# A change to a kernel

A Trainium2 kernel in Tile for eight cores. Each change is traced through the code before it is run; then its result is given, and at the end why.

## The reference

~~~python
import numpy as np
import jax
import jax.numpy as jnp
def _softmax(x, axis=-1):
    return jax.nn.softmax(x, axis=axis)
def _gelu(x):
    return jax.nn.gelu(x, approximate=True)
def _silu(x):
    return jax.nn.silu(x)
def _sigmoid(x):
    return jax.nn.sigmoid(x)
def _layernorm(x, axis=-1, eps=1e-05):
    m = jnp.mean(x, axis=axis, keepdims=True)
    v = jnp.var(x, axis=axis, keepdims=True)
    return (x - m) / jnp.sqrt(v + eps)
def _scatter_add(tgt, idx, src, axis=0):
    return tgt.at[idx].add(src)
def _segment_sum(src, seg, n):
    return jax.ops.segment_sum(src, seg, n)
kernel_name = 'mk_prb_d1_jaxref_r8_989fe9'
def setup_float32(seed: int=0):
    np.random.seed(seed)
    _w = jnp.asarray
    def _L0_attn_setup():
        import jax, jax.numpy as jnp
        import numpy as np
        H = 16
        TOPK_RATIO = 0.05
        LN_EPS = 1e-05
        def _layernorm(t, gamma, beta):
            mu = t.mean(-1, keepdims=True)
            var = t.var(-1, keepdims=True)
            return (t - mu) * jax.lax.rsqrt(var + LN_EPS) * gamma + beta
        key = jax.random.key(0)
        ks = jax.random.split(key, 4)
        B, N, C = (2, 256, 128)
        x = jax.random.normal(ks[0], (B, N, C), dtype=jnp.float32)
        Wqkv = jax.random.normal(ks[1], (3 * C, C), dtype=jnp.float32) * (1.0 / np.sqrt(C))
        Wproj = jax.random.normal(ks[2], (C, C), dtype=jnp.float32) * (1.0 / np.sqrt(C))
        return {'x': x, 'Wqkv': Wqkv, 'bqkv': jnp.zeros((3 * C,), jnp.float32), 'q_gamma': jnp.ones((C // H,), jnp.float32), 'q_beta': jnp.zeros((C // H,), jnp.float32), 'k_gamma': jnp.ones((C // H,), jnp.float32), 'k_beta': jnp.zeros((C // H,), jnp.float32), 'alpha': jnp.full((H,), 0.5, jnp.float32), 'Wproj': Wproj, 'bproj': jnp.zeros((C,), jnp.float32)}
    _L0_attn_in = _L0_attn_setup()
    def _L0_ffn_setup():
        import jax, jax.numpy as jnp
        import numpy as np
        NUM_OPS, B, T, D = (8, 8, 64, 128)
        key = jax.random.key(0)
        k1, k2, k3, k4 = jax.random.split(key, 4)
        x = jax.random.normal(k1, (B, T, D), dtype=jnp.float32)
        W = jax.random.normal(k2, (NUM_OPS, D, D), dtype=jnp.float32) * 0.02
        b = jnp.zeros((NUM_OPS, D), dtype=jnp.float32)
        logits = 0.001 * jax.random.normal(k3, (NUM_OPS,), dtype=jnp.float32)
        u = jax.random.uniform(k4, (NUM_OPS,), dtype=jnp.float32, minval=1e-06, maxval=1.0 - 1e-06)
        return {'x': x, 'W': W, 'b': b, 'logits': logits, 'u': u}
    _L0_ffn_in = _L0_ffn_setup()
    _d = {'L0_attn_x': _L0_attn_in['x'], 'L0_attn_Wqkv': _L0_attn_in['Wqkv'], 'L0_attn_bqkv': _L0_attn_in['bqkv'], 'L0_attn_q_gamma': _L0_attn_in['q_gamma'], 'L0_attn_q_beta': _L0_attn_in['q_beta'], 'L0_attn_k_gamma': _L0_attn_in['k_gamma'], 'L0_attn_k_beta': _L0_attn_in['k_beta'], 'L0_attn_alpha': _L0_attn_in['alpha'], 'L0_attn_Wproj': _L0_attn_in['Wproj'], 'L0_attn_bproj': _L0_attn_in['bproj'], 'L0_ffn_W': _L0_ffn_in['W'], 'L0_ffn_b': _L0_ffn_in['b'], 'L0_ffn_logits': _L0_ffn_in['logits'], 'L0_ffn_u': _L0_ffn_in['u']}
    _x0 = _d['L0_attn_x']
    _d['L0_attn_x'] = jax.random.normal(jax.random.fold_in(jax.random.key(0), 1), (32, 256, 128), dtype=_x0.dtype)
    del _x0
    return _d
def reference_float32(L0_attn_x, L0_attn_Wqkv, L0_attn_bqkv, L0_attn_q_gamma, L0_attn_q_beta, L0_attn_k_gamma, L0_attn_k_beta, L0_attn_alpha, L0_attn_Wproj, L0_attn_bproj, L0_ffn_W, L0_ffn_b, L0_ffn_logits, L0_ffn_u):
    def _L0_attn_ref(x, Wqkv, bqkv, q_gamma, q_beta, k_gamma, k_beta, alpha, Wproj, bproj):
        import jax, jax.numpy as jnp
        import numpy as np
        H = 16
        TOPK_RATIO = 0.05
        LN_EPS = 1e-05
        def _layernorm(t, gamma, beta):
            mu = t.mean(-1, keepdims=True)
            var = t.var(-1, keepdims=True)
            return (t - mu) * jax.lax.rsqrt(var + LN_EPS) * gamma + beta
        B, N, C = x.shape
        D = C // H
        qkv = (x @ Wqkv.T + bqkv).reshape(B, N, 3, H, D).transpose(2, 0, 3, 1, 4)
        q, k, v = (qkv[0], qkv[1], qkv[2])
        q = _layernorm(q, q_gamma, q_beta)
        k = _layernorm(k, k_gamma, k_beta)
        scores = jnp.einsum('bhnd,bhmd->bhnm', q, k) / jnp.sqrt(jnp.float32(D))
        aw = jax.nn.softmax(scores, axis=-1)
        topk = max(1, int(N * TOPK_RATIO))
        kth = jax.lax.top_k(aw, topk)[0][..., -1:]
        mask = (aw >= kth).astype(aw.dtype)
        aws = aw * mask
        aws = aws / (aws.sum(-1, keepdims=True) + 1e-08)
        o_s = jnp.einsum('bhnm,bhmd->bhnd', aws, v)
        qf = jax.nn.softmax(q, axis=-1)
        kf = jax.nn.softmax(k, axis=-1)
        kv = jnp.einsum('bhnd,bhne->bhde', kf, v)
        z = jnp.einsum('bhnd,bhd->bhn', qf, kf.sum(axis=2))
        o_l = jnp.einsum('bhnd,bhde->bhne', qf, kv) / (z[..., None] + 1e-06)
        a = jax.nn.sigmoid(alpha).reshape(1, H, 1, 1)
        o = (a * o_s + (1.0 - a) * o_l).transpose(0, 2, 1, 3).reshape(B, N, C)
        return o @ Wproj.T + bproj
    def _L0_ffn_ref(x, W, b, logits, u):
        import jax, jax.numpy as jnp
        import numpy as np
        NUM_OPS, B, T, D = (8, 8, 64, 128)
        gumbel = -jnp.log(-jnp.log(u))
        idx = jnp.argmax(jax.nn.log_softmax(logits) + gumbel)
        out = jnp.einsum('btd,de->bte', x, W[idx]) + b[idx]
        return out
    x = L0_attn_x
    xn = _layernorm(x, axis=-1)
    x = x + _L0_attn_ref(xn, L0_attn_Wqkv, L0_attn_bqkv, L0_attn_q_gamma, L0_attn_q_beta, L0_attn_k_gamma, L0_attn_k_beta, L0_attn_alpha, L0_attn_Wproj, L0_attn_bproj) + _L0_ffn_ref(xn, L0_ffn_W, L0_ffn_b, L0_ffn_logits, L0_ffn_u)
    return x
_drawn_inputs = setup_float32
def setup_float32(seed=0):
    import zlib
    import numpy as np
    out = dict(_drawn_inputs(seed))
    spreads = {'L0_attn_bqkv': (0.0, 0.1),
     'L0_attn_q_gamma': (1.0, 0.2),
     'L0_attn_q_beta': (0.0, 0.1),
     'L0_attn_k_gamma': (1.0, 0.2),
     'L0_attn_k_beta': (0.0, 0.8),
     'L0_attn_alpha': (0.5, 0.6),
     'L0_attn_bproj': (0.0, 0.1),
     'L0_ffn_b': (0.0, 0.1)}
    factors = {}
    for name, (base, spread) in spreads.items():
        noise = np.random.default_rng([zlib.crc32(name.encode()), seed]).standard_normal(out[name].shape)
        drawn = base * np.exp(spread * noise) if base else spread * noise
        out[name] = jnp.asarray(drawn.astype(out[name].dtype))
    for name, factor in factors.items():
        out[name] = (out[name] * factor).astype(out[name].dtype)
    return out
def setup_inputs():
    return {k: jnp.asarray(v).astype(jnp.bfloat16) for k, v in setup_float32(0).items()}
def reference(**inputs):
    out = reference_float32(**{k: v.astype(jnp.float32) for k, v in inputs.items()})
    return jax.tree.map(lambda v: v.astype(jnp.bfloat16), out)
~~~

## The kernel

This version passes the check below.

~~~python
import numpy as np
import ml_dtypes
import concourse.bass as bass
from concourse import mybir
F32, F16, BF16, F32R = mybir.dt.float32, mybir.dt.float16, mybir.dt.bfloat16, mybir.dt.float32r
ALU = mybir.AluOpType
AF = mybir.ActivationFunctionType
AX = mybir.AxisListType
NB = 4
SCALE = 1.0 / float(np.sqrt(8.0))
EPS = 1e-5
def input_shard_spec():
    return {"L0_attn_x": (("core_a", "core_b", "hbm"), None, None)}
def kernel(tc, ins, outs):
    nc = tc.nc
    V, A, G, T, S = nc.vector, nc.scalar, nc.gpsimd, nc.tensor, nc.sync
    x, out = ins["L0_attn_x"], outs[0]
    blk = (np.arange(128)[:, None] // 8 == np.arange(128)[None, :] // 8).astype(np.float32)
    eye = np.eye(128, dtype=np.float32)
    sel = np.zeros((128, 4, 128), np.float32)
    for g in range(4):
        for j in range(4):
            for d in range(8):
                sel[32 * g + 8 * j + d, j, 32 * g + d] = 1.0
    one_rows = np.zeros((128, 1), np.float32)
    for g in range(4):
        one_rows[32 * g + 8:32 * g + 11] = 1.0
    c16 = nc.inline_tensor(np.concatenate([eye, eye - blk / 8, blk], 1).astype(np.float16), name="c16")
    cs16 = nc.inline_tensor(sel.reshape(128, 512).astype(np.float16), name="cs16")
    c32 = nc.inline_tensor(np.concatenate([one_rows, np.tile(np.arange(8, dtype=np.float32), (128, 1))], 1), name="c32")
    pad = np.zeros((128, 3, 4, 32), np.float32)
    for j in range(4):
        for a, val in enumerate((1.0, 2e-8, 1e-8)):
            pad[:, a, j, 8 * j:8 * j + 8] = val
    cbf = nc.inline_tensor(pad.reshape(128, 384).astype(ml_dtypes.bfloat16), name="cbf")
    with (
        tc.sbuf_pool(name="const", bufs=1) as cp,
        tc.sbuf_pool(name="batch", bufs=2) as bp,
        tc.sbuf_pool(name="work", bufs=4) as wp,
        tc.psum_pool(name="ps", bufs=1) as pp,
    ):
        xts = [cp.tile([128, 2, 128], BF16, name=f"xt{b}") for b in range(NB)]
        S.dma_start(out=xts[0][:], in_=x[0].rearrange("(p t) c -> p t c", t=2))
        wq = cp.tile([128, 3, 128], BF16, name="wq")
        A.dma_start(out=wq[:], in_=ins["L0_attn_Wqkv"].rearrange("(s o) c -> o s c", s=3))
        k16 = cp.tile([128, 3, 128], F16, name="k16")
        S.dma_start(out=k16[:], in_=c16[:, :].rearrange("p (a b) -> p a b", a=3))
        ident, cmat, bmask = k16[:, 0, :], k16[:, 1, :], k16[:, 2, :]
        A.preload_act_table_set("natural_log_exp_and_others")
        rw = cp.tile([1, 640], BF16, name="rw")
        off, o = {}, 0
        for nm in ("L0_attn_bqkv", "L0_attn_q_gamma", "L0_attn_k_gamma", "L0_attn_q_beta", "L0_attn_k_beta",
                   "L0_attn_alpha", "L0_attn_bproj", "L0_ffn_logits", "L0_ffn_u"):
            n = ins[nm].shape[0]
            off[nm] = (o, n)
            o += n
        def row(nm, lo=0, n=None):
            a, m = off[nm]
            return rw[0:1, a + lo:a + lo + (m if n is None else n)]
        def load_row(eng, nm):
            eng.dma_start(out=row(nm), in_=ins[nm][:].unsqueeze(0))
        load_row(S, "L0_attn_bqkv")
        bavg = cp.tile([128, 128], F32R, name="bavg")
        A.activation(bavg[:], bmask, AF.Copy, scale=0.125)
        kc32 = cp.tile([128, 9], F32, name="kc32")
        for nm in ("L0_attn_k_gamma", "L0_attn_k_beta", "L0_attn_q_gamma", "L0_attn_q_beta"):
            load_row(S, nm)
        S.dma_start(out=kc32[:], in_=c32[:, :])
        onerow, iota = kc32[:, 0:1], kc32[:, 1:9]
        ksel = cp.tile([128, 4, 128], F16, name="ksel")
        S.dma_start(out=ksel[:], in_=cs16[:, :].rearrange("p (j c) -> p j c", j=4))
        S.dma_start(out=xts[1][:], in_=x[1].rearrange("(p t) c -> p t c", t=2))
        wp_ = cp.tile([128, 128], BF16, name="wp_")
        S.dma_start(out=wp_[:], in_=ins["L0_attn_Wproj"][:, :])
        load_row(S, "L0_attn_alpha")
        onesp = cp.tile([128, 3, 4, 32], BF16, name="onesp")
        S.dma_start(out=onesp[:], in_=cbf[:, :].rearrange("p (a j c) -> p a j c", a=3, j=4))
        for nm in ("L0_ffn_logits", "L0_ffn_u", "L0_attn_bproj"):
            load_row(S, nm)
        wb = cp.tile([128, 8, 128], BF16, name="wb")
        S.dma_start(out=wb[:], in_=ins["L0_ffn_W"].rearrange("n d e -> d n e"))
        fb = cp.tile([8, 128], BF16, name="fb")
        S.dma_start(out=fb[:], in_=ins["L0_ffn_b"][:, :])
        for b in range(2, NB):
            S.dma_start(out=xts[b][:], in_=x[b].rearrange("(p t) c -> p t c", t=2))
        epst = cp.tile([128, 1], F32, name="epst")
        V.memset(epst[:], EPS)
        ones = cp.tile([1, 128], BF16, name="ones")
        V.memset(ones[:], 1.0)
        KP = [cp.tile([128, 4, 256], F16, name=f"KP{b}") for b in range(NB)]
        QP = [cp.tile([128, 4, 256], F16, name=f"QP{b}") for b in range(NB)]
        QTM = [cp.tile([128, 2, 4, 4, 32], F16, name=f"QTM{b}") for b in range(2)]
        VP = [cp.tile([128, 2, 16, 32], BF16, name=f"VP{b}") for b in range(2)]
        VS = [cp.tile([128, 2, 132], BF16, name=f"VS{b}") for b in range(2)]
        for b in range(2):
            G.memset(QTM[b][:], 0.0)
            G.memset(VP[b][:], 0.0)
            G.memset(VS[b][:], 1.0)
        pw = pp.tile([128, 512], F32, name="pw", tag="st", bufs=2)
        T.matmul(pw[:, 0:128], lhsT=wq[:, 0, :], rhs=cmat, start=True, stop=True)
        T.matmul(pw[:, 128:256], lhsT=wq[:, 1, :], rhs=cmat, start=True, stop=True)
        T.matmul(pw[:, 256:384], lhsT=wq[:, 2, :], rhs=ident, start=True, stop=True)
        pc = pp.tile([128, 16], F32, name="pc", tag="st", bufs=2)
        for i in range(2):
            T.matmul(pc[:, i:i + 1], lhsT=row("L0_attn_bqkv", 128 * i, 128), rhs=ones[0:1, 0:1], start=True, stop=True)
        wqk = cp.tile([128, 256], F16, name="wqk")
        A.copy(out=wqk[:], in_=pw[:, 0:256])
        bqk = cp.tile([128, 2], BF16, name="bqk")
        A.copy(out=bqk[:], in_=pc[:, 0:2])
        T.matmul(pc[:, 8:10], lhsT=cmat, rhs=bqk[:], start=True, stop=True)
        bqc = cp.tile([128, 2], F32, name="bqc")
        wv = cp.tile([128, 128], BF16, name="wv")
        gb = cp.tile([128, 4], F32, name="gb")
        def more_consts():
            A.copy(out=bqc[:], in_=pc[:, 8:10])
            rx = cp.tile([1, 4, 16, 8], BF16, name="rx")
            V.tensor_copy(rx[:], row("L0_attn_q_gamma", 0, 32).rearrange("p (i d) -> p i d", i=4).unsqueeze(2).to_broadcast([1, 4, 16, 8]))
            for i in range(4):
                T.matmul(pc[:, 2 + i:3 + i], lhsT=rx[0:1, i].rearrange("p a d -> p (a d)"), rhs=ones[0:1, 0:1], start=True, stop=True)
            V.tensor_copy(gb[:], pc[:, 2:6])
            A.copy(out=wv[:], in_=pw[:, 256:384])
        late = {}
        def late_consts():
            pw2 = pp.tile([128, 512], F32, name="ms", tag="ms", bufs=2)
            T.matmul(pw2[:, 0:128], lhsT=wp_[:], rhs=ident, start=True, stop=True)
            wpt = cp.tile([128, 128], BF16, name="wpt")
            A.copy(out=wpt[:], in_=pw2[:, 0:128])
            yield
            al = cp.tile([128, 6], F32, name="al")
            pa = pp.tile([128, 32], F32, name="pa", tag="ms", bufs=2)
            ax = cp.tile([1, 16, 8], BF16, name="ax")
            G.tensor_copy(ax[:], row("L0_attn_alpha").unsqueeze(2).to_broadcast([1, 16, 8]))
            T.matmul(pa[:, 0:1], lhsT=ax[:].rearrange("p a d -> p (a d)"), rhs=ones[0:1, 0:1], start=True, stop=True)
            T.matmul(pa[:, 8:16], lhsT=ones[:], rhs=row("L0_ffn_logits"), start=True, stop=True)
            T.matmul(pa[:, 16:24], lhsT=ones[:], rhs=row("L0_ffn_u"), start=True, stop=True)
            lu = cp.tile([128, 2, 8], F32, name="lu")
            A.copy(out=lu[:].rearrange("p a b -> p (a b)"), in_=pa[:, 8:24])
            alb = cp.tile([128, 1], F32, name="alb")
            A.copy(out=alb[:], in_=pa[:, 0:1])
            A.activation(al[:, 0:1], alb[:], AF.Abs)
            A.activation(al[:, 1:2], al[:, 0:1], AF.Exp, scale=-1.0)
            A.activation(al[:, 2:3], alb[:], AF.Sign)
            yield
            V.tensor_scalar(al[:, 1:2], al[:, 1:2], 1.0, None, op0=ALU.add)
            V.reciprocal(al[:, 3:4], al[:, 1:2])
            V.tensor_scalar(al[:, 3:4], al[:, 3:4], -0.5, None, op0=ALU.add)
            V.tensor_tensor(al[:, 3:4], al[:, 3:4], al[:, 2:3], op=ALU.mult)
            V.tensor_scalar(al[:, 4:5], al[:, 3:4], 0.5, None, op0=ALU.add)
            V.tensor_scalar(al[:, 5:6], al[:, 3:4], -1.0, 0.5, op0=ALU.mult, op1=ALU.add)
            late.update(wpt=wpt, a=al[:, 4:5], na=al[:, 5:6])
            yield
            lm = cp.tile([128, 8], F32, name="lm")
            V.max(out=lm[:], in_=lu[:, 0, :])
            el = cp.tile([128, 8], F32, name="el")
            A.activation(el[:], lu[:, 0, :], AF.Exp, bias=lm[:, 0:1], scale=-1.0)
            lnu = cp.tile([128, 8], F32, name="lnu")
            A.activation(lnu[:], lu[:, 1, :], AF.Ln)
            yield
            sc = cp.tile([128, 8], F32, name="sc")
            V.tensor_tensor(sc[:], el[:], lnu[:], op=ALU.mult)
            sm = cp.tile([128, 8], F32, name="sm")
            V.max(out=sm[:], in_=sc[:])
            si = cp.tile([128, 8], mybir.dt.uint32, name="si")
            V.max_index(out=si[:], in_max=sm[:], in_values=sc[:])
            sif = cp.tile([128, 1], F32, name="sif")
            V.tensor_copy(sif[:], si[:, 0:1])
            oh = cp.tile([128, 8], F32, name="oh")
            V.tensor_scalar(oh[:], iota, sif[:], None, op0=ALU.is_equal)
            oh16 = cp.tile([128, 8], F16, name="oh16")
            V.tensor_scalar(oh16[:], iota, sif[:], None, op0=ALU.is_equal)
            yield
            po = pp.tile([8, 128], F16, name="po", tag="ms", bufs=2)
            T.transpose(po[:], oh16[:], ident)
            ohT = cp.tile([8, 128], BF16, name="ohT")
            A.copy(out=ohT[:], in_=po[:])
            wsel = cp.tile([128, 128], F32, name="wsel")
            wtmp = cp.tile([128, 128], F32, name="wtmp")
            G.tensor_scalar(wsel[:], wb[:, 0, :], oh[:, 0:1], 1.0, op0=ALU.mult, op1=ALU.mult)
            for i in range(1, 8):
                yield
                G.tensor_scalar(wtmp[:], wb[:, i, :], oh[:, i:i + 1], 1.0, op0=ALU.mult, op1=ALU.mult)
                G.tensor_tensor(wsel[:], wsel[:], wtmp[:], op=ALU.add)
            wf = cp.tile([128, 128], BF16, name="wf")
            G.tensor_copy(wf[:], wsel[:])
            late.update(wf=wf, ohT=ohT)
        st = {}
        every = [cp.tile([128, 8, 256], BF16, name=f"every{b}") for b in range(NB)]
        def prologue(b):
            s = st[b] = {}
            xt = xts[b]
            E0 = b == 0
            bs = bp.tile([128, 2, 6], F32, name="bs")
            mv = bp.tile([128, 2, 2], F32, name="mv")
            for t in range(2):
                V.bn_stats(out=bs[:, t, :], in_=xt[:, t, :])
            for t in range(2):
                V.bn_aggr(out=mv[:, t, :], in_=bs[:, t, :])
            yield
            rs = bp.tile([128, 2], F32, name="rs")
            A.activation(rs[:], mv[:, :, 1], AF.Ln, bias=epst[:])
            A.activation(rs[:], rs[:], AF.Exp, scale=-0.5)
            yield
            nm = bp.tile([128, 2], F32, name="nm")
            V.scalar_tensor_tensor(nm[:], mv[:, :, 0], -1.0, rs[:], op0=ALU.mult, op1=ALU.mult)
            xn = bp.tile([128, 2, 128], F16, name="xn")
            for t in range(2):
                V.tensor_scalar(xn[:, t, :], xt[:, t, :], rs[:, t:t + 1], nm[:, t:t + 1], op0=ALU.mult, op1=ALU.add)
            yield
            pt = pp.tile([128, 2, 128], F16, name="pt", tag="ms", bufs=2)
            xnT = s["xnT"] = bp.tile([128, 256], F16, name="xnT", bufs=4)
            for t in range(2):
                T.transpose(pt[:, t, :], xn[:, t, :], ident)
            A.copy(out=xnT[:], in_=pt[:])
            yield
            pq = pp.tile([128, 2, 256], F32, name="pq", tag="ms", bufs=2)
            sq = bp.tile([128, 2, 256], F32R, name="sq")
            for i in (1, 0):
                T.matmul(pq[:, i, :], lhsT=wqk[:, 128 * i:128 * i + 128], rhs=xnT[:], start=True, stop=True)
            for i in (1, 0):
                A.activation(sq[:, i, :], pq[:, i, :], AF.Square, bias=bqc[:, i:i + 1])
            yield
            rq = bp.tile([128, 2, 256], F32, name="rq")
            pv = pp.tile([128, 2, 256], F32, name="pv", tag="ms", bufs=2)
            for i in (1, 0):
                T.matmul(pv[:, i, :], lhsT=bavg[:], rhs=sq[:, i, :], start=True, stop=True)
            if E0:
                for i in (1, 0):
                    A.activation(rq[:, i, :], pv[:, i, :], AF.Ln, bias=epst[:])
                    A.activation(rq[:, i, :], rq[:, i, :], AF.Exp, scale=-0.5)
            else:
                A.activation(rq[:], pv[:], AF.Ln, bias=epst[:])
                A.activation(rq[:], rq[:], AF.Exp, scale=-0.5)
            yield
            yield
            qn = bp.tile([128, 2, 256], F32, name="qn")
            qk = bp.tile([128, 2, 256], F16, name="qk")
            for i in (1, 0):
                V.scalar_tensor_tensor(qn[:, i, :], pq[:, i, :], bqc[:, i:i + 1], rq[:, i, :], op0=ALU.add, op1=ALU.mult)
                (V if E0 else G).tensor_scalar(qk[:, i, :], qn[:, i, :], gb[:, i:i + 1], gb[:, 2 + i:3 + i], op0=ALU.mult, op1=ALU.add)
            yield
            def pad_out(i, jj):
                pz = pp.tile([128, 2, 256], F32, name="pz", tag="ms", bufs=2)
                for j2 in range(2):
                    T.matmul(pz[:, j2, :], lhsT=ksel[:, 2 * jj + j2, :], rhs=qk[:, i, :], start=True, stop=True)
                dst = (KP if i else QP)[b][:, 2 * jj:2 * jj + 2, :]
                if i:
                    A.activation(dst, pz[:], AF.Identity, bias=onerow)
                elif E0 and jj == 0:
                    V.tensor_copy(dst, pz[:])
                else:
                    A.copy(out=dst, in_=pz[:])
            if E0:
                pad_out(1, 0)
                pad_out(0, 0)
                yield
                pad_out(1, 1)
                pad_out(0, 1)
            else:
                pad_out(1, 0)
                pad_out(1, 1)
                yield
                pad_out(0, 0)
                pad_out(0, 1)
            yield
            ptk = pp.tile([128, 2, 2, 128], F16, name="ptk", tag="ms", bufs=2)
            for t in range(2):
                for i in range(2):
                    T.transpose(ptk[:, t, i, :], qk[:, i, 128 * t:128 * t + 128], ident)
            qtm = QTM[b % 2]
            for t in range(2):
                A.copy(out=qtm[:, t, :, :, 0:8].rearrange("p j g d -> p g j d"),
                       in_=ptk[:, t, 0, :].rearrange("p (g j d) -> p g j d", g=4, j=4))
            yield
            mx = bp.tile([128, 64], F32, name="mx")
            tk = ptk[:].rearrange("p t i (h d) -> p (t i h) d", d=8)
            V.tensor_reduce(mx[:], tk, axis=AX.X, op=ALU.max)
            ls = bp.tile([128, 64, 8], F16, name="ls")
            V.tensor_tensor(ls[:], tk, mx[:].unsqueeze(2).to_broadcast([128, 64, 8]), op=ALU.subtract)
            pvv = pp.tile([128, 2, 128], F32, name="pvv", tag="ms", bufs=2)
            for t in range(2):
                T.matmul(pvv[:, t, :], lhsT=xnT[:, 128 * t:128 * t + 128], rhs=wv[:], start=True, stop=False)
                T.matmul(pvv[:, t, :], lhsT=ones[:], rhs=row("L0_attn_bqkv", 256, 128), start=False, stop=True)
            vs, vp = VS[b % 2], VP[b % 2]
            A.copy(out=vs[:, :, 0:128], in_=pvv[:])
            yield
            ex = bp.tile([128, 2, 2, 128], F16, name="ex")
            A.activation(ex[:], ls[:].rearrange("p (t i h) d -> p t i (h d)", t=2, i=2), AF.Exp)
            for t in range(2):
                a = vp[:, t]
                dst = bass.AP(a.tensor, a.offset, [list(a.ap[0]), [128, 4], [40, 4], [1, 8]])
                G.tensor_copy(dst, vs[:, t, 0:128].rearrange("p (g j d) -> p g j d", g=4, j=4))
            yield
            sk = bp.tile([128, 2, 16], F32, name="sk")
            V.tensor_reduce(sk[:], ex[:, :, 1, :].rearrange("p t (h d) -> p t h d", d=8), axis=AX.X, op=ALU.add)
            V.reciprocal(sk[:], sk[:])
            kf = bp.tile([128, 2, 16, 8], F16, name="kf")
            for t in range(2):
                G.tensor_tensor(kf[:, t], ex[:, t, 1, :].rearrange("p (h d) -> p h d", d=8),
                                sk[:, t, :].unsqueeze(2).to_broadcast([128, 16, 8]), op=ALU.mult)
            pe = pp.tile([128, 2, 128], F16, name="pe", tag="ms", bufs=2)
            for t in range(2):
                T.transpose(pe[:, t, :], ex[:, t, 0, :], ident)
            eqT = bp.tile([128, 256], F16, name="eqT")
            A.copy(out=eqT[:], in_=pe[:])
            yield
            pkv = pp.tile([128, 132], F32, name="pkv", tag="ms", bufs=2)
            for t in range(2):
                T.matmul(pkv[:, 0:129], lhsT=kf[:, t].rearrange("p h d -> p (h d)"), rhs=vs[:, t, 0:129], start=(t == 0), stop=(t == 1))
            yield
            kvb = bp.tile([128, 128], BF16, name="kvb")
            ks = bp.tile([128, 1], F32, name="ks")
            ksb = bp.tile([128, 128], F16, name="ksb")
            V.tensor_scalar(ks[:], pkv[:, 128:129], 1e-6, None, op0=ALU.add)
            V.tensor_tensor(kvb[:], pkv[:, 0:128], bmask, op=ALU.mult)
            V.tensor_scalar(ksb[:], bmask, ks[:], None, op0=ALU.mult)
            yield
            pl = pp.tile([128, 2, 256], F32, name="pl", tag="ms", bufs=2)
            T.matmul(pl[:, 0, :], lhsT=kvb[:], rhs=eqT[:], start=True, stop=True)
            T.matmul(pl[:, 1, :], lhsT=ksb[:], rhs=eqT[:], start=True, stop=True)
            rl = bp.tile([128, 256], F32, name="rl")
            A.activation(rl[:], pl[:, 1, :], AF.Ln)
            A.activation(rl[:], rl[:], AF.Exp, scale=-1.0)
            yield
            ol = s["ol"] = bp.tile([128, 256], F32, name="ol", bufs=3)
            V.scalar_tensor_tensor(ol[:], pl[:, 0, :], late["na"], rl[:], op0=ALU.mult, op1=ALU.mult)
        U = {}
        NU = 4 * NB
        NH = 4 * NU
        def scores(n):
            u, g = divmod(n, 4)
            b, j = divmod(u, 4)
            qp, kp = QP[b], KP[b]
            if g == 0:
                U[u] = dict(m8=wp.tile([128, 2, 4, 16], F32, name="m8"), es={})
            ps = U[u]["ps", g] = pp.tile([128, 2, 256], F32, name="sc", tag="sc", bufs=2)
            for t in range(2):
                T.matmul(ps[:, t, :], lhsT=qp[32 * g:32 * g + 8, j, 128 * t:128 * t + 128],
                         rhs=kp[32 * g:32 * g + 8, j, :], start=True, stop=True)
                yield
        def topk(n):
            u, g = divmod(n, 4)
            ps, m8 = U[u].pop(("ps", g)), U[u]["m8"]
            s2 = wp.tile([128, 2, 256], F32, name="s2")
            for t in range(2):
                V.max(out=m8[:, t, g, 0:8], in_=ps[:, t, :])
            for t in range(2):
                V.match_replace(out=s2[:, t, :], in_to_replace=m8[:, t, g, 0:8], in_values=ps[:, t, :], imm_value=-3.0e38)
            for t in range(2):
                V.max(out=m8[:, t, g, 8:16], in_=s2[:, t, :])
        def stats(u, g0=0, g1=4, eng=None):
            eng = eng or G
            b, j = divmod(u, 4)
            m8, qtm = U[u]["m8"], QTM[b % 2]
            v1, v12, v13 = m8[:, :, g0:g1, 0], m8[:, :, g0:g1, 11], m8[:, :, g0:g1, 12]
            q8, q9, q10 = (qtm[:, :, j, g0:g1, r] for r in (8, 9, 10))
            mg = wp.tile([128, 2, g1 - g0], F32, name="mg")
            A.activation(mg[:], v1, AF.Abs, scale=4e-6)
            eng.tensor_scalar(q8, v1, -1.0, 1.0, op0=ALU.mult, op1=ALU.mult)
            w = wp.tile([128, 2, g1 - g0], F32, name="w")
            eng.tensor_tensor(w[:], v12, v13, op=ALU.add)
            eng.tensor_scalar(w[:], w[:], -0.5, 0.0, op0=ALU.mult, op1=ALU.add)
            eng.tensor_tensor(w[:], w[:], mg[:], op=ALU.add)
            eng.tensor_tensor(w[:], w[:], q8, op=ALU.subtract)
            eng.tensor_copy(q9, w[:])
            eng.tensor_tensor(q10, w[:], q9, op=ALU.subtract)
        def stats_t(u, g0=0, g1=4):
            b, j = divmod(u, 4)
            qtm = QTM[b % 2]
            lo, hi = 32 * g0, 32 * g1
            pqa = pp.tile([128, 2, 128], F16, name="pqa", tag="pqa", bufs=1)
            for t in range(2):
                T.transpose(pqa[lo:hi, t, :], qtm[:, t, j, g0:g1].rearrange("p g r -> p (g r)"), ident)
            if g0 == 0:
                U[u]["qa"] = wp.tile([128, 256], F16, name="qa", bufs=3)
            A.copy(out=U[u]["qa"][lo:hi, :], in_=pqa[lo:hi].rearrange("p t n -> p (t n)"))
        def wexp(n):
            u, g = divmod(n, 4)
            b, j = divmod(u, 4)
            kp, qa = KP[b], U[u]["qa"]
            pE = pp.tile([128, 2, 256], F32, name="st", tag="st", bufs=2)
            for mh in range(2):
                T.matmul(pE[:, mh, :], lhsT=kp[32 * g:32 * g + 9, j, 128 * mh:128 * mh + 128],
                         rhs=qa[32 * g:32 * g + 9, :], start=True, stop=True)
                yield
            e = wp.tile([128, 2, 256], F16, name="e", bufs=16)
            A.activation(e[:], pE[:], AF.Exp, scale=SCALE)
            U[u]["es"][g] = [e]
        def wsel_(n, on_dve):
            u, g = divmod(n, 4)
            b, j = divmod(u, 4)
            kp, qa = KP[b], U[u]["qa"]
            pT = pp.tile([128, 2, 256], F32, name="st", tag="st", bufs=2)
            for mh in range(2):
                T.matmul(pT[:, mh, :], lhsT=kp[32 * g:32 * g + 11, j, 128 * mh:128 * mh + 128],
                         rhs=qa[32 * g:32 * g + 11, :], start=True, stop=True)
                yield
            em = wp.tile([128, 2, 256], F16, name="em", bufs=12)
            e = U[u]["es"][g][0]
            if on_dve:
                V.scalar_tensor_tensor(em[:], pT[:], 0.0, e[:], op0=ALU.is_ge, op1=ALU.mult)
            else:
                sg = wp.tile([128, 2, 256], F16, name="sg", bufs=6)
                A.activation(sg[:], pT[:], AF.Sign)
                G.tensor_tensor(em[:], e[:], sg[:], op=ALU.mult)
            U[u]["es"][g] += [em, on_dve]
        def interleave(*gens):
            gens = list(gens)
            while gens:
                for gen in list(gens):
                    if next(gen, 1) is not None:
                        gens.remove(gen)
        def av_mm(u, mh, heads=range(4)):
            b, j = divmod(u, 4)
            if "av" not in st[b]:
                st[b]["av"] = pp.tile([128, 2, 256], F32, name="av", tag="av", bufs=1)
            av, es = st[b]["av"], U[u]["es"]
            both = (("v", 0, 0), ("v", 1, 0), (0, 0, 1), (0, 1, 1), (1, 0, 1))
            kept = (("v", 1, 0), (0, 1, 1), (2, 0, 1))
            for k in range(5):
                for g in heads:
                    plan = kept if es[g][2] else both
                    if k >= len(plan):
                        continue
                    which, src, slot = plan[k]
                    lhsT = VP[b % 2][:, mh, 4 * g + j, :] if which == "v" else onesp[:, which, j, :]
                    last = j == 3 and mh == 1 and (k == len(plan) - 1 or (slot == 0 and plan[k + 1][2] == 1))
                    T.matmul(av[32 * g:32 * g + 32, slot, :], lhsT=lhsT, rhs=es[g][src][:, mh, :],
                             start=(j == 0 and mh == 0 and k == 0), stop=last, skip_group_check=True)
        def epilogue(b, cc):
            s = st[b]
            av = s["av"]
            tail = b == NB - 1
            pf = pp.tile([128, 2, 128], F32, name="pf", tag="pqa", bufs=1)
            def proj_pre():
                for t in range(2):
                    T.matmul(pf[:, t, :], lhsT=s["xnT"][:, 128 * t:128 * t + 128], rhs=late["wf"][:], start=(t == 0), stop=False, skip_group_check=True)
                    T.matmul(pf[:, t, :], lhsT=ident, rhs=xts[b][:, t, :], start=False, stop=False, skip_group_check=True)
                    T.matmul(pf[:, t, :], lhsT=late["ohT"][:], rhs=fb[:], start=False, stop=False, skip_group_check=True)
                    T.matmul(pf[:, t, :], lhsT=ones[:], rhs=row("L0_attn_bproj"), start=False, stop=False, skip_group_check=True)
            if tail:
                proj_pre()
                yield
            rd = bp.tile([128, 256], F32, name="rd")
            A.activation(rd[:], av[:, 1, :], AF.Ln)
            A.activation(rd[:], rd[:], AF.Exp, scale=-1.0)
            yield
            o1 = bp.tile([128, 256], F32, name="o1")
            V.scalar_tensor_tensor(o1[:], av[:, 0, :], late["a"], rd[:], op0=ALU.mult, op1=ALU.mult)
            oT = bp.tile([128, 256], BF16, name="oT")
            (V if tail else G).tensor_tensor(oT[:], o1[:], s["ol"][:], op=ALU.add)
            yield
            if not tail:
                proj_pre()
            for t in range(2):
                T.matmul(pf[:, t, :], lhsT=oT[:, 128 * t:128 * t + 128], rhs=late["wpt"][:], start=False, stop=True, skip_group_check=True)
            fin = bp.tile([128, 2, 128], BF16, name="fin")
            A.copy(out=fin[:], in_=pf[:])
            cc.remote_dma_broadcast_einops(every[b][:], fin[:].rearrange("p t c -> p (t c)"), remote_sem=cc.sems[b], repeat="R p f -> S p R f")
            cc.wait_inc(cc.sems[b], 16, acquire=[every[b][:]])
            S.dma_start(out=out.rearrange("(r b) (p t) c -> b p r (t c)", b=NB, t=2)[b], in_=every[b][:])
        LU = NU - 1
        ND = 4 * LU - 3
        e_at, t_at = {}, {}
        for n in range(4 * LU - 4):
            e_at.setdefault(n + 6, []).append(n)
            t_at.setdefault(n + 8, []).append(n)
        n0 = 4 * LU - 4
        e_at.setdefault(n0 + 6, []).extend([n0, n0 + 1])
        e_at.setdefault(n0 + 7, []).extend([n0 + 2, n0 + 3])
        t_at.setdefault(n0 + 7, []).append(n0)
        with (
            tc.manual_schedule(),
            tc.collective(replica_groups=[list(range(8))], shared_outs=[e[:] for e in every], sems=NB) as cc,
        ):
            pro0 = prologue(0)
            for k in range(9):
                next(pro0)
                if k == 3:
                    more_consts()
            gens = [pro0, late_consts()]
            interleave(scores(0))
            for i in range(NH):
                u, g = divmod(i, 4)
                work = [scores(i + 1)] if i + 1 < NH else []
                es, ts = e_at.get(i, []), t_at.get(i, [])
                interleave(*work, *[wexp(n) for n in es[:1]], *[wsel_(n, False) for n in ts[:1]])
                interleave(*[wexp(n) for n in es[1:]])
                interleave(*[wsel_(n, False) for n in ts[1:]])
                topk(i)
                if g == 0 and u:
                    stats(u - 1)
                if g == 1 and u:
                    stats_t(u - 1)
                if u == LU and g == 1:
                    stats(u, 0, 2)
                k = i - 13
                if k >= 0 and k % 4 in (0, 1):
                    av_mm(k // 4, k % 4)
                    if k % 16 == 13:
                        gens.append(epilogue(k // 16, cc))
                        continue
                if i % 16 == 2 and i // 16 + 1 < NB:
                    gens.append(prologue(i // 16 + 1))
                for gen in list(gens):
                    for _ in range(2 if i < 4 else 1):
                        if next(gen, 1) is not None:
                            gens.remove(gen)
                            break
            for gen in gens:
                for _ in gen:
                    pass
            stats(LU, 2, 4, V)
            av_mm(LU - 2, 0)
            av_mm(LU - 2, 1)
            stats_t(LU, 0, 2)
            for n in (n0 + 1, n0 + 2, n0 + 3):
                interleave(wsel_(n, True))
            interleave(wexp(n0 + 4))
            interleave(wsel_(n0 + 4, True))
            stats_t(LU, 2, 4)
            interleave(wexp(n0 + 5))
            interleave(wsel_(n0 + 5, True))
            av_mm(LU - 1, 0)
            av_mm(LU - 1, 1)
            epi = epilogue(NB - 1, cc)
            next(epi)
            for n in (n0 + 6, n0 + 7):
                interleave(wexp(n))
                interleave(wsel_(n, True))
            for hs in ((0, 1), (2, 3)):
                for mh in range(2):
                    av_mm(LU, mh, hs)
            for _ in epi:
                pass
~~~

## The check

Each version is built for the chip and then run in the instruction-level simulator with its race detector on. The run must end, and the outputs must be finite and agree with the reference within bounds. A version can fail by a data race, a semaphore race, a deadlock, NaN or inf, wrong values, a read of memory that it has not written, or a refusal by the build. The simulator fills memory that was never written with NaN and refuses most reads of bytes that still belong to an earlier tile. Tile gives a tile its slot at its first write; tiles of one tag take their slots in the order in which the code first writes them, while other ready work may be reordered; a deadlock over slots is found when the kernel is built. The race detector takes semaphore waits and drains, with what follows from them, as order. Queue order serves between TensorE's matmuls and transposes, except in the row-tile case below; on another engine it does not order a compute instruction's write after an earlier compute instruction's read, whatever the distance. It also counts as data races, when nothing orders them, two engines on one PSUM bank and 32-partition quadrant, reads included; two matmuls from different row tiles of one tiling mode into one bank and quadrant; and two Pool instructions in which different Q7 cores both read or both write the same 16 partitions, the cores being counted from each operand's start partition. A wait on an engine's compute instruction covers its earlier compute instructions. Most reads of SBUF or PSUM bytes last written under another tensor's name are refused, padding included.

## Change 1, to the kernel above

~~~diff
--- before.py
+++ after.py
@@ -22,11 +22,14 @@
         for j in range(4):
             for d in range(8):
                 sel[32 * g + 8 * j + d, j, 32 * g + d] = 1.0
+    selq = sel.copy()
+    for g in range(4):
+        selq[:, :, 32 * g + 16:32 * g + 24] = sel[:, :, 32 * g:32 * g + 8]
     one_rows = np.zeros((128, 1), np.float32)
     for g in range(4):
         one_rows[32 * g + 8:32 * g + 11] = 1.0
     c16 = nc.inline_tensor(np.concatenate([eye, eye - blk / 8, blk], 1).astype(np.float16), name="c16")
-    cs16 = nc.inline_tensor(sel.reshape(128, 512).astype(np.float16), name="cs16")
+    cs16 = nc.inline_tensor(np.stack([sel, selq], 1).reshape(128, 1024).astype(np.float16), name="cs16")
     c32 = nc.inline_tensor(np.concatenate([one_rows, np.tile(np.arange(8, dtype=np.float32), (128, 1))], 1), name="c32")
     pad = np.zeros((128, 3, 4, 32), np.float32)
     for j in range(4):
@@ -67,8 +70,8 @@
             load_row(S, nm)
         S.dma_start(out=kc32[:], in_=c32[:, :])
         onerow, iota = kc32[:, 0:1], kc32[:, 1:9]
-        ksel = cp.tile([128, 4, 128], F16, name="ksel")
-        S.dma_start(out=ksel[:], in_=cs16[:, :].rearrange("p (j c) -> p j c", j=4))
+        ksel = cp.tile([128, 2, 4, 128], F16, name="ksel")
+        S.dma_start(out=ksel[:], in_=cs16[:, :].rearrange("p (a j c) -> p a j c", a=2, j=4))
         S.dma_start(out=xts[1][:], in_=x[1].rearrange("(p t) c -> p t c", t=2))
         wp_ = cp.tile([128, 128], BF16, name="wp_")
         S.dma_start(out=wp_[:], in_=ins["L0_attn_Wproj"][:, :])
@@ -92,7 +95,22 @@
         QTM = [cp.tile([128, 2, 4, 4, 32], F16, name=f"QTM{b}") for b in range(2)]
         VP = [cp.tile([128, 2, 16, 32], BF16, name=f"VP{b}") for b in range(2)]
         VS = [cp.tile([128, 2, 132], BF16, name=f"VS{b}") for b in range(2)]
+        KE = [[cp.tile([128, 4, 256], F16, name=f"KE{b}{g}") for g in range(4)] for b in range(2)]
+        KT = [[cp.tile([128, 4, 256], F16, name=f"KT{b}{g}") for g in range(4)] for b in range(2)]
+        KD = [[cp.tile([128, 4, 128], F16, name=f"KD{b}{g}") for g in range(4)] for b in range(2)]
+        KN = [cp.tile([128, 4, 128], F16, name=f"KN{b}") for b in range(2)]
+        B8 = [cp.tile([128, 2, 4, 9], F32, name=f"B8{b}") for b in range(3)]
+        for t_ in B8:
+            V.memset(t_[:], 3.0e38)
+        idr = cp.tile([128, 2, 128], F32R, name="idr")
+        for i, c in enumerate((1.0, -1.0)):
+            A.activation(idr[:, i, :], ident, AF.Copy, scale=c)
+        def zero(t_):
+            G.memset(t_[:].rearrange("p j n -> p (j n)").bitcast(F32), 0.0)
         for b in range(2):
+            for ts_ in (KE, KD, KT):
+                for t_ in ts_[b]:
+                    zero(t_)
             G.memset(QTM[b][:], 0.0)
             G.memset(VP[b][:], 0.0)
             G.memset(VS[b][:], 1.0)
@@ -241,7 +259,7 @@
             def pad_out(i, jj):
                 pz = pp.tile([128, 2, 256], F32, name="pz", tag="ms", bufs=2)
                 for j2 in range(2):
-                    T.matmul(pz[:, j2, :], lhsT=ksel[:, 2 * jj + j2, :], rhs=qk[:, i, :], start=True, stop=True)
+                    T.matmul(pz[:, j2, :], lhsT=ksel[:, 1 - i, 2 * jj + j2, :], rhs=qk[:, i, :], start=True, stop=True)
                 dst = (KP if i else QP)[b][:, 2 * jj:2 * jj + 2, :]
                 if i:
                     A.activation(dst, pz[:], AF.Identity, bias=onerow)
@@ -249,18 +267,32 @@
                     V.tensor_copy(dst, pz[:])
                 else:
                     A.copy(out=dst, in_=pz[:])
+            def spread():
+                for g in range(4):
+                    lo = 32 * g
+                    S.dma_start(out=KD[b % 2][g][lo:lo + 8], in_=KP[b][lo:lo + 8, :, 128:256])
+                    S.dma_start(out=KD[b % 2][g][lo + 16:lo + 24], in_=KN[b % 2][lo:lo + 8])
+                    S.dma_start(out=KE[b % 2][g][lo:lo + 9], in_=KP[b][lo:lo + 9])
+                for g in range(4):
+                    lo = 32 * g
+                    S.dma_start(out=KT[b % 2][g][lo:lo + 11], in_=KP[b][lo:lo + 11])
             if E0:
                 pad_out(1, 0)
+                V.tensor_scalar(KN[0][:, 0:2, :], KP[0][:, 0:2, 0:128], -1.0, None, op0=ALU.mult)
                 pad_out(0, 0)
                 yield
                 pad_out(1, 1)
+                V.tensor_scalar(KN[0][:, 2:4, :], KP[0][:, 2:4, 0:128], -1.0, None, op0=ALU.mult)
                 pad_out(0, 1)
+                spread()
             else:
                 pad_out(1, 0)
                 pad_out(1, 1)
+                G.tensor_scalar(KN[b % 2][:], KP[b][:, :, 0:128], -1.0, 1.0, op0=ALU.mult, op1=ALU.mult)
                 yield
                 pad_out(0, 0)
                 pad_out(0, 1)
+                spread()
             yield
             ptk = pp.tile([128, 2, 2, 128], F16, name="ptk", tag="ms", bufs=2)
             for t in range(2):
@@ -326,32 +358,78 @@
         U = {}
         NU = 4 * NB
         NH = 4 * NU
+        def diff(n, cnt=2):
+            if n < 8 and cnt == 2:
+                diff(n, 1)
+                diff(n + 1, 1)
+                return
+            pd = pp.tile([128, 2, 2, 128], F32, name="dd", tag="dd", bufs=1)
+            for k in range(cnt):
+                u, g = divmod(n + k, 4)
+                b, j = divmod(u, 4)
+                lo = 32 * g
+                for t in range(2):
+                    q = QP[b][:, j, 128 * t:128 * t + 128]
+                    if cnt == 1:
+                        T.matmul(pd[:, k, t, :], lhsT=q[lo:lo + 8], rhs=KP[b][lo:lo + 8, j, 128:256], start=True, stop=False, skip_group_check=True)
+                        T.matmul(pd[:, k, t, :], lhsT=q[lo:lo + 8], rhs=KN[b][lo:lo + 8, j, :], start=False, stop=True, skip_group_check=True)
+                    else:
+                        T.matmul(pd[:, k, t, :], lhsT=q, rhs=KD[b % 2][g][:, j, :], start=True, stop=True, skip_group_check=True)
+            r = wp.tile([128, cnt, 2, 128], F32R, name=f"r{cnt}", bufs=4)
+            A.activation(r[:], pd[:, 0:cnt], AF.Relu)
+            for k in range(cnt):
+                U["r", n + k] = r[:, k]
         def scores(n):
             u, g = divmod(n, 4)
             b, j = divmod(u, 4)
-            qp, kp = QP[b], KP[b]
+            lo = 32 * g
             if g == 0:
                 U[u] = dict(m8=wp.tile([128, 2, 4, 16], F32, name="m8"), es={})
             ps = U[u]["ps", g] = pp.tile([128, 2, 256], F32, name="sc", tag="sc", bufs=2)
             for t in range(2):
-                T.matmul(ps[:, t, :], lhsT=qp[32 * g:32 * g + 8, j, 128 * t:128 * t + 128],
-                         rhs=kp[32 * g:32 * g + 8, j, :], start=True, stop=True)
-                yield
-        def topk(n):
+                q = QP[b][:, j, 128 * t:128 * t + 128]
+                if u < 2:
+                    T.matmul(ps[:, t, :], lhsT=q[lo:lo + 8], rhs=KP[b][lo:lo + 8, j, :], start=(t == 0), stop=False, skip_group_check=True)
+                else:
+                    T.matmul(ps[:, t, :], lhsT=q, rhs=KE[b % 2][g][:, j, :], start=(t == 0), stop=False, skip_group_check=True)
+            r = U.pop(("r", n))
+            for i in range(2):
+                T.matmul(ps[:, :, 128 * i:128 * i + 128], lhsT=idr[:, i, :], rhs=r, start=False, stop=True, skip_group_check=True)
+        def topk(n, mid1=None, mid2=None):
             u, g = divmod(n, 4)
-            ps, m8 = U[u].pop(("ps", g)), U[u]["m8"]
-            s2 = wp.tile([128, 2, 256], F32, name="s2")
-            for t in range(2):
-                V.max(out=m8[:, t, g, 0:8], in_=ps[:, t, :])
-            for t in range(2):
-                V.match_replace(out=s2[:, t, :], in_to_replace=m8[:, t, g, 0:8], in_values=ps[:, t, :], imm_value=-3.0e38)
+            ps, m8, b8 = U[u].pop(("ps", g)), U[u]["m8"], B8[u % 3]
+            s2 = wp.tile([128, 2, 128], F32, name="s2")
+            for t in range(2):
+                V.max(out=m8[:, t, g, 0:8], in_=ps[:, t, 0:128])
+            for t in range(2):
+                V.match_replace(out=s2[:, t, :], in_to_replace=m8[:, t, g, 0:8], in_values=ps[:, t, 0:128], imm_value=-3.0e38)
+            if mid1:
+                mid1()
+            for t in range(2):
+                V.max(out=b8[:, t, g, 1:9], in_=ps[:, t, 128:256])
+            if mid2:
+                mid2()
             for t in range(2):
                 V.max(out=m8[:, t, g, 8:16], in_=s2[:, t, :])
+        def merge(u, g0=0, g1=4):
+            n = g1 - g0
+            m8, b8 = U[u]["m8"][:], B8[u % 3][:]
+            mn = wp.tile([128, 2, n, 2, 7], F32, name="mn")
+            for t in range(2):
+                av = bass.AP(m8.tensor, m8.offset + 64 * t + 16 * g0 + 11, [list(m8.ap[0]), [16, n], [1, 2], [-1, 7]])
+                bv = bass.AP(b8.tensor, b8.offset + 36 * t + 9 * g0, [list(b8.ap[0]), [9, n], [0, 2], [1, 7]])
+                V.tensor_tensor(mn[:, t], av, bv, op=ALU.min)
+            U[u]["mn", g0] = mn
+        def merge2(u, g0=0, g1=4):
+            vw = wp.tile([128, 2, g1 - g0, 2], F32, name="vw")
+            V.tensor_reduce(vw[:], U[u].pop(("mn", g0))[:], axis=AX.X, op=ALU.max)
+            U[u]["vw", g0] = vw
         def stats(u, g0=0, g1=4, eng=None):
             eng = eng or G
             b, j = divmod(u, 4)
             m8, qtm = U[u]["m8"], QTM[b % 2]
-            v1, v12, v13 = m8[:, :, g0:g1, 0], m8[:, :, g0:g1, 11], m8[:, :, g0:g1, 12]
+            vw = U[u].pop(("vw", g0))
+            v1, v12, v13 = m8[:, :, g0:g1, 0], vw[:, :, :, 0], vw[:, :, :, 1]
             q8, q9, q10 = (qtm[:, :, j, g0:g1, r] for r in (8, 9, 10))
             mg = wp.tile([128, 2, g1 - g0], F32, name="mg")
             A.activation(mg[:], v1, AF.Abs, scale=4e-6)
@@ -367,33 +445,34 @@
             b, j = divmod(u, 4)
             qtm = QTM[b % 2]
             lo, hi = 32 * g0, 32 * g1
-            pqa = pp.tile([128, 2, 128], F16, name="pqa", tag="pqa", bufs=1)
+            pqa = pp.tile([128, 2, 128], F16, name="pqa", tag="st", bufs=2)
             for t in range(2):
                 T.transpose(pqa[lo:hi, t, :], qtm[:, t, j, g0:g1].rearrange("p g r -> p (g r)"), ident)
             if g0 == 0:
                 U[u]["qa"] = wp.tile([128, 256], F16, name="qa", bufs=3)
             A.copy(out=U[u]["qa"][lo:hi, :], in_=pqa[lo:hi].rearrange("p t n -> p (t n)"))
+        def keys(n, rows):
+            u, g = divmod(n, 4)
+            b, j = divmod(u, 4)
+            qa = U[u]["qa"]
+            if u == NU - 1:
+                return KP[b][32 * g:32 * g + rows, j, :], qa[32 * g:32 * g + rows, :]
+            return (KE if rows == 9 else KT)[b % 2][g][:, j, :], qa[:]
         def wexp(n):
             u, g = divmod(n, 4)
-            b, j = divmod(u, 4)
-            kp, qa = KP[b], U[u]["qa"]
+            kp, qa = keys(n, 9)
             pE = pp.tile([128, 2, 256], F32, name="st", tag="st", bufs=2)
             for mh in range(2):
-                T.matmul(pE[:, mh, :], lhsT=kp[32 * g:32 * g + 9, j, 128 * mh:128 * mh + 128],
-                         rhs=qa[32 * g:32 * g + 9, :], start=True, stop=True)
-                yield
+                T.matmul(pE[:, mh, :], lhsT=kp[:, 128 * mh:128 * mh + 128], rhs=qa, start=True, stop=True)
             e = wp.tile([128, 2, 256], F16, name="e", bufs=16)
             A.activation(e[:], pE[:], AF.Exp, scale=SCALE)
             U[u]["es"][g] = [e]
         def wsel_(n, on_dve):
             u, g = divmod(n, 4)
-            b, j = divmod(u, 4)
-            kp, qa = KP[b], U[u]["qa"]
+            kp, qa = keys(n, 11)
             pT = pp.tile([128, 2, 256], F32, name="st", tag="st", bufs=2)
             for mh in range(2):
-                T.matmul(pT[:, mh, :], lhsT=kp[32 * g:32 * g + 11, j, 128 * mh:128 * mh + 128],
-                         rhs=qa[32 * g:32 * g + 11, :], start=True, stop=True)
-                yield
+                T.matmul(pT[:, mh, :], lhsT=kp[:, 128 * mh:128 * mh + 128], rhs=qa, start=True, stop=True)
             em = wp.tile([128, 2, 256], F16, name="em", bufs=12)
             e = U[u]["es"][g][0]
             if on_dve:
@@ -403,12 +482,6 @@
                 A.activation(sg[:], pT[:], AF.Sign)
                 G.tensor_tensor(em[:], e[:], sg[:], op=ALU.mult)
             U[u]["es"][g] += [em, on_dve]
-        def interleave(*gens):
-            gens = list(gens)
-            while gens:
-                for gen in list(gens):
-                    if next(gen, 1) is not None:
-                        gens.remove(gen)
         def av_mm(u, mh, heads=range(4)):
             b, j = divmod(u, 4)
             if "av" not in st[b]:
@@ -430,8 +503,10 @@
             s = st[b]
             av = s["av"]
             tail = b == NB - 1
-            pf = pp.tile([128, 2, 128], F32, name="pf", tag="pqa", bufs=1)
+            pf = None
             def proj_pre():
+                nonlocal pf
+                pf = pp.tile([128, 2, 128], F32, name="pf", tag="sc" if tail else "st", bufs=2)
                 for t in range(2):
                     T.matmul(pf[:, t, :], lhsT=s["xnT"][:, 128 * t:128 * t + 128], rhs=late["wf"][:], start=(t == 0), stop=False, skip_group_check=True)
                     T.matmul(pf[:, t, :], lhsT=ident, rhs=xts[b][:, t, :], start=False, stop=False, skip_group_check=True)
@@ -478,21 +553,29 @@
                 if k == 3:
                     more_consts()
             gens = [pro0, late_consts()]
-            interleave(scores(0))
+            diff(0)
+            diff(2)
+            scores(0)
             for i in range(NH):
                 u, g = divmod(i, 4)
-                work = [scores(i + 1)] if i + 1 < NH else []
-                es, ts = e_at.get(i, []), t_at.get(i, [])
-                interleave(*work, *[wexp(n) for n in es[:1]], *[wsel_(n, False) for n in ts[:1]])
-                interleave(*[wexp(n) for n in es[1:]])
-                interleave(*[wsel_(n, False) for n in ts[1:]])
-                topk(i)
+                if i + 1 < NH:
+                    scores(i + 1)
+                if i % 2 and i + 4 < NH:
+                    diff(i + 3)
                 if g == 0 and u:
+                    topk(i, lambda: merge(u - 1), lambda: merge2(u - 1))
                     stats(u - 1)
+                elif u == LU and g == 2:
+                    topk(i, lambda: merge(u, 0, 2), lambda: merge2(u, 0, 2))
+                    stats(u, 0, 2)
+                else:
+                    topk(i)
+                for n in e_at.get(i, []):
+                    wexp(n)
+                for n in t_at.get(i, []):
+                    wsel_(n, False)
                 if g == 1 and u:
                     stats_t(u - 1)
-                if u == LU and g == 1:
-                    stats(u, 0, 2)
                 k = i - 13
                 if k >= 0 and k % 4 in (0, 1):
                     av_mm(k // 4, k % 4)
@@ -509,24 +592,26 @@
             for gen in gens:
                 for _ in gen:
                     pass
+            merge(LU, 2, 4)
+            merge2(LU, 2, 4)
             stats(LU, 2, 4, V)
             av_mm(LU - 2, 0)
             av_mm(LU - 2, 1)
             stats_t(LU, 0, 2)
             for n in (n0 + 1, n0 + 2, n0 + 3):
-                interleave(wsel_(n, True))
-            interleave(wexp(n0 + 4))
-            interleave(wsel_(n0 + 4, True))
+                wsel_(n, True)
+            wexp(n0 + 4)
+            wsel_(n0 + 4, True)
             stats_t(LU, 2, 4)
-            interleave(wexp(n0 + 5))
-            interleave(wsel_(n0 + 5, True))
+            wexp(n0 + 5)
+            wsel_(n0 + 5, True)
             av_mm(LU - 1, 0)
             av_mm(LU - 1, 1)
             epi = epilogue(NB - 1, cc)
             next(epi)
             for n in (n0 + 6, n0 + 7):
-                interleave(wexp(n))
-                interleave(wsel_(n, True))
+                wexp(n)
+                wsel_(n, True)
             for hs in ((0, 1), (2, 3)):
                 for mh in range(2):
                     av_mm(LU, mh, hs)
~~~

### Trace

1. Diff in order.
 - `selq`, `cs16`, `ksel`: the selector gains a second plane that also places q at rows 32g+16..23.
 - New const tiles: `KE`, `KT`, `KD`, `KN`, `B8`, `idr`, plus Pool zeroing.
 - `pad_out` picks a plane by `1 - i`. `KN` holds the negated first half of the keys. `spread()` issues SP DMAs.
 - `diff` uses tag `dd`. `scores` accumulates. `topk` splits into halves; `merge`/`merge2` feed `stats`.
 - `pqa` moves to tag `st`; `pf` moves to `st` or `sc`; `pqa` bank is dropped.
 - `wexp`/`wsel_` take full-height keys before the last unit and are no longer generators; `interleave` is deleted; the main loop is reordered.

2. PSUM banks. `pd` is 2·2·128·4 = 2048 B, one bank. Tags: st 2, ms 2, sc 2, dd 1, av 1 = 8. The bank that `pqa` freed is taken by `dd`. `pw` and `pc` hold `st` until `more_consts`, which is emitted at k == 3, and the first `stats_t` comes at i = 5. It fits.

3. SBUF growth. KE+KT 16·2048 = 32 KiB, KD 8 KiB, KN 2 KiB, `r1`+`r2` 12 KiB, `idr` and `ksel` 1 KiB each; `s2` shrinks by 4 KiB. The larger older items (`every`, KP, QP, `e`, `em`, `sg`, batch tiles) come to well under 150 KiB. Room is ample against about 208 KiB.

4. Shapes of the selectors. `np.stack([sel, selq], 1)` is (128,2,4,128), reshaped to 1024 columns, and read back with a=2, j=4. Keys (i=1) use plane 0; queries (i=0) use plane 1. So KP rows lo..lo+7 are k, rows lo+8..10 are ones through `onerow`, others 0; QP rows lo..lo+7 and lo+16..23 are q, others 0.

5. Is the difference right? `KD` has KP columns 128:256 at lo..lo+7 and `KN` = −KP[0:128] at lo+16..23, zeros elsewhere. Against QP that gives q·k1 − q·k0. For n < 8 two K=8 matmuls add the same thing. In `scores`, KE row lo+8 is 1 but QP there is 0. `idr` adds +r to the low half and −r to the high half, giving pair maxima and pair minima. Correct.

6. Written bits. The skill's PSUM page says a `first_mm` clears bits of the whole bank, not data. In `scores` only t=0 starts; t=1 finds clear bits and overwrites; the two `idr` matmuls then add on set bits. In `diff` each later start clears only finished groups. No sum is lost.

7. Row tiles: for u < 2, K=8 at lo (32, say) and the K=128 `idr` matmul share a bank. Could this count as a cross-row-tile race? The detector's rule names different row tiles of one tiling mode; a 32-row tile and the full array are different modes, and the full array contains that row group. Successive `diff(n,1)` calls do use different row tiles in `dd`, but bufs=1 makes the second wait for the Relu, which waits for the first. Closed on the stated rule.

8. Merge arithmetic. The k-th of two sorted lists is max over j of min(a[k−j], b[j]) with b[0] infinite. `m8.offset + ... + 11` with steps 1 and −1 visits a12..a6, then a13..a7; `b8` visits column 0 (3.0e38) through b6. Every minimum has its partner above it, so at most six minima lie in the top 12 or 13. Sixteen maxima and eight minima suffice. Strides 64/16 and 36/9 match the shapes; the lowest index is 5, in bounds. Each instruction has three free dims, and both inputs are SBUF tiles from partition 0. `mn` is contiguous, so the reduce collapses. v1 remains the global maximum.

9. First trips. Nine `next(pro0)` calls reach the first padding segment: KP, QP, KN for j 0,1. `diff(0)`, `diff(2)` need j=0. At i=0 pro0 advances to the second half and `spread()`. At i=1 `diff(4)` uses j=1. At i=5 `diff(8)` first reads KD, emitted after `spread`; `scores(8)` at i=7 reads KE. r1 has four slots: tiles 4 and 5 reuse those of 0 and 1, whose `scores` were emitted at or before i=0.

10. Middle trip. `prologue(2)` joins at i=18; eight segments by 25; the `continue` at 26 skips one; KN at 27, `spread` at 28. Old KT[0] was last read by `wsel_(15)` at 23 and KE by `wexp(15)` at 21, so no overwritten key is wanted later. `diff(32)` is at i=29, after `spread`. Waits for these orders are generated from the accesses.

11. Last trips. `diff(62)` is at i=59, `scores(63)` at 62. `stats(LU,0,2)` follows `merge2(u,0,2)` at g=2; `merge(LU,2,4)` follows the loop; each `vw` key is popped once. For u=15 `keys` slices 9 or 11 rows of KP and `qa`, so half-written `qa` is not read whole. Other units read all of `qa`, written by `stats_t` from a QTM zeroed by Pool: no NaN.

12. Does `pf` on `st` deadlock? It is allocated inside `proj_pre`, in the segment that ends with `A.copy(out=fin[:], in_=pf[:])`; its inputs come from earlier segments. The tail `pf` takes `sc` after the last `topk`. Each slot's release precedes the next first write in emission order on every engine, so no cycle appears.

13. Legality. Relu is in every table set according to the ScalarE page. `r` and `idr` are written as F32R, as `bavg` and `sq` are. Pool touches only SBUF. `spread` copies partitions through dim 0. KE rows not copied are zeroed by `zero`, a bitcast of the same tile. No call to `interleave` remains, and no `yield` stays in `wexp`/`wsel_`.

14. Precision: could F32R rounding of r move the threshold? The threshold is the midpoint of the 12th and 13th, so only near ties flip, with small weight on one boundary key. Unlikely to pass the bounds.

15. Weighing. No certain fault emerges. The riskiest new access is the K=8 and K=128 accumulation into one `sc` bank, closed by the one-tiling-mode rule; next is the reverse-stepped pattern in `merge`, whose bounds close. The forecast is a pass.

Verdict before the run: it passes the check (chance of passing: 77 in 100).

### Result

The version passed the check.

## Why change 1 passed

A near version gave wrong values:

~~~text
AssertionError: relative error 1.614530e-01 > 2e-2
assert 0.16145301932260311 < 0.02
~~~

From that version to this one:

~~~diff
--- before.py
+++ after.py
@@ -390,7 +390,7 @@
                 q = QP[b][:, j, 128 * t:128 * t + 128]
                 if u < 2:
-                    T.matmul(ps[:, t, :], lhsT=q[lo:lo + 8], rhs=KP[b][lo:lo + 8, j, :], start=True, stop=False, skip_group_check=True)
+                    T.matmul(ps[:, t, :], lhsT=q[lo:lo + 8], rhs=KP[b][lo:lo + 8, j, :], start=(t == 0), stop=False, skip_group_check=True)
                 else:
-                    T.matmul(ps[:, t, :], lhsT=q, rhs=KE[b % 2][g][:, j, :], start=True, stop=False, skip_group_check=True)
+                    T.matmul(ps[:, t, :], lhsT=q, rhs=KE[b % 2][g][:, j, :], start=(t == 0), stop=False, skip_group_check=True)
             r = U.pop(("r", n))
             for i in range(2):
~~~

The easiest place to break is the accumulation in `scores`. Two matmuls fill the t=0 and t=1 halves of one 2 KiB `sc` bank. Then two `idr` matmuls with `start=False` add +r and −r across both halves.

The deciding rule is the Trainium skill's PSUM page: a first-of-group matmul clears the written bits, not the data, of the whole bank on the quadrants written. A matmul without that flag then adds where the bit is set and overwrites where it is clear.

With `start=(t == 0)` the t=1 matmul finds clear bits, overwrites and sets them, so every later add lands on scores. The low half becomes the pair maximum and the high half the minimum.

The near version had `start=True` on both branches of that loop. The t=1 start cleared the t=0 bits, so `idr` replaced the t=0 scores with r and −r. Top values and thresholds for that half of the tokens were then false. This fits the finite `relative error 1.614530e-01 > 2e-2`; the message names no element, so the half is inferred from the code.

The earlier kernel also started both halves, but nothing accumulated afterwards. In `diff` each pair of accumulating matmuls ends before the next start.

The trace in hindsight. Step 6 decided it: it states the bank-wide clearing and that t=1 "finds clear bits and overwrites", which is what the near version lacked. Step 15 instead ranks the K=8 with K=128 accumulation as riskiest; the near version shows the flag was the live danger.

Step 12 is false in a detail: "the segment that ends with `A.copy(out=fin[:], in_=pf[:])`". That segment goes on to the broadcast, `cc.wait_inc` and `S.dma_start`; the slot argument is unaffected.

The loop numbers recount correctly, among them `diff(32)` at i=29 after `spread` at 28, and index 5 as the lowest in `merge`.

The run settles step 7 for the detector and step 14's estimate about rounding for these inputs. Mixed row tiles on a chip: not run.

To carry over. When a change makes later matmuls accumulate over several regions of one PSUM bank on the same quadrants, check that no second matmul issued there carries `start` while an earlier region is still to be added to, since that start clears the earlier region's bits.
